# A change to a kernel

A Trainium2 kernel in Tile for eight cores. Each change is traced through the code before it is run; then its result is given, and at the end why.

## The inputs

From the reference program:

~~~python
kernel_name = 'mk_adaln_d1_jaxref_r8_b23a58'
~~~

The reference program's inputs, by name, type and shape, before any split over the cores:

~~~text
L0_attn_x: bfloat16 [2, 2048, 128]
L0_attn_Wi: bfloat16 [384, 128]
L0_attn_conv_w: bfloat16 [192, 1, 4]
L0_attn_conv_b: bfloat16 [192]
L0_attn_Wg: bfloat16 [384, 192]
L0_attn_bg: bfloat16 [384]
L0_attn_forget_base: bfloat16 [192]
L0_attn_Wo: bfloat16 [128, 192]
L0_ffn_centroids: bfloat16 [8, 128]
L0_ffn_ln_g: bfloat16 [8, 128]
L0_ffn_ln_b: bfloat16 [8, 128]
L0_ffn_w1: bfloat16 [8, 128, 512]
L0_ffn_b1: bfloat16 [8, 512]
L0_ffn_w2: bfloat16 [8, 512, 128]
L0_ffn_b2: bfloat16 [8, 128]
L0_c: bfloat16 [2, 128]
L0_wmod: bfloat16 [128, 768]
~~~

## The kernel

This version passes the check below. Parts that the changes do not touch are left out, as marked.

~~~python
import math
import ml_dtypes
import numpy as np
import concourse.bass as bass
import concourse.tile as tile
from concourse import mybir
from concourse.libnrt import ArmIdentity
from concourse.kernels.custom_comms.operand import get_peer_info
F32 = mybir.dt.float32
F16 = mybir.dt.float16
I32 = mybir.dt.int32
BF = mybir.dt.bfloat16
AF = mybir.ActivationFunctionType
OP = mybir.AluOpType
ENG = mybir.EngineType
GROUPS = [list(range(8))]
D = 128
HID = 192
NT = 4
E = 8
FF = 512
EPS = 1e-5
WARM0 = 8
WARM1 = 5
def input_shard_spec():
    return {
        "L0_attn_x": ("core_a", None, None),
        "L0_c": ("core_a", None),
    }
def _core_table():
    t = np.zeros((8, 16), np.float32)
    for r in range(8):
        t[r, 0] = 0.0 if r % 4 == 0 else 1.0
        t[r, 1] = 0.0 if r % 4 == 3 else 1.0
        if r > 0:
            t[r, 2 + r - 1] = 1.0
    return t
def _consts_b():
    t = np.zeros((128, 288), np.float32)
    t[:, 0:128] = np.eye(128)
    t[:, 128:256] = np.triu(np.ones((128, 128)), 1)
    t[:, 256:288] = np.tile(np.arange(8) - 16, 4)[None, :]
    return t.astype(ml_dtypes.bfloat16)
def _consts_16():
    return np.eye(128, dtype=np.float16)
def _consts_f():
    t = np.zeros((128, 296), np.float32)
    t[:, 0:8] = np.arange(8)[None, :] * 128 + np.arange(128)[:, None] - 2048
    t[:, 8:40] = np.tile(np.arange(8, 0, -1), 4)[None, :]
    t[:, 40:168] = np.eye(128)
    t[:, 168:296] = np.eye(128) - 1.0 / 128
    return t
def kernel(tc, ins, outs):
# ... lines 54 to 57 left out
    cent, ln_g, ln_b = ins["L0_ffn_centroids"], ins["L0_ffn_ln_g"], ins["L0_ffn_ln_b"]
    w1, b1, w2, b2 = ins["L0_ffn_w1"], ins["L0_ffn_b1"], ins["L0_ffn_w2"], ins["L0_ffn_b2"]
    c_in, wmod_in = ins["L0_c"], ins["L0_wmod"]
    out = outs[0]
    core_d = nc.inline_tensor(_core_table(), name="core_c")
    cb_d = nc.inline_tensor(_consts_b(), name="consts_b")
    c16_d = nc.inline_tensor(_consts_16(), name="consts_16")
    iota_d = nc.inline_tensor((np.arange(1024) - 2048).astype(np.float16).reshape(1, 1024), name="iota_c")
# ... lines 66 to 68 left out
    with sb_cm as sb, ps_cm as ps, tc.manual_schedule(engines={ENG.PE, ENG.DVE, ENG.Activation, ENG.Pool}):
        V, A, T, G = nc.vector, nc.scalar, nc.tensor, nc.gpsimd
        def S(shape, dt, name):
            return sb.tile(shape, dt, name=name)
        def P(shape, dt, name, tag, bufs):
            return ps.tile(shape, dt, name=name, tag=tag, bufs=bufs)
        pid_s = nc.sync.partition_id()
        off = (pid_s % 4) * 512
        xf = x_in[:, :, :].flatten_outer_dims()
        x_sb = S([128, NT, D], BF, "x_sb")
        xh = S([3, D], BF, "xh")
        hoff = ((pid_s + 3) % 4) * 512 + 509
        core = S([128, 16], F32, "core")
        c_col = S([128, 1], BF, "c_col")
        rf = S([3, 64], BF, "rf")
        rb = S([9, 64], BF, "rb")
        wi = S([128, 4, D], BF, "wi")
        cwb = S([128, HID, 4], BF, "cwb")
        wmod = S([128, 6 * D], BF, "wmod")
        wg = S([128, 3, HID], BF, "wg")
        wo = S([128, HID], BF, "wo")
        cstb = S([128, 288], BF, "cstb")
        id16 = S([128, 128], F16, "id16")
        iota = S([128, 1024], F16, "iota")
        cstf = S([128, 296], F32, "cstf")
        cg = S([24, D], BF, "cg")
        b1r = S([8, FF], BF, "b1r")
        b2r = S([128, E * D], BF, "b2r")
        w1_sb = S([128, E, FF], BF, "w1_sb")
        w2_sb = S([128, E, 4, D], BF, "w2_sb")
        epsc = S([128, 1], F32, "epsc")
        pre0 = S([128, 1], F32, "pre0")
        with nc.allow_non_contiguous_dma(reason="small parameter columns"):
            wiv = Wi[:, :].rearrange("(g r) d -> r g d", r=HID)
            wgv = Wg[:, :].rearrange("(g r) d -> r g d", r=HID)
            A.dma_start(out=rf[:], in_=fb[:].rearrange("(a b) -> a b", b=64))
            A.dma_start(out=wi[:, 0:4:2, :], in_=wiv[0:128])
            nc.sync.dma_start(out=x_sb[:], in_=xf[bass.ds(off, 512), :].rearrange("(p i) d -> p i d", i=NT))
            nc.sync.dma_start(out=xh[:], in_=xf[bass.ds(hoff, 3), :])
            nc.sync.dma_start(out=core[:], in_=core_d[bass.ds(pid_s, 1), :].broadcast_to((128, 16)))
            G.dma_start(out=c_col[:], in_=c_in[0, :].unsqueeze(1))
            G.dma_start(out=cstb[:], in_=cb_d[:, :])
            G.dma_start(out=wmod[:], in_=wmod_in[:, :])
            G.dma_start(out=cwb[:].rearrange("p h k -> p (h k)"), in_=conv_w[:, :, :].rearrange("h o k -> o (h k)").broadcast_to((128, HID * 4)))
            V.memset(epsc[:], EPS)
            A.activation(pre0[:], epsc[:], AF.Softplus)
            A.dma_start(out=wi[0:64, 1:4:2, :], in_=wiv[128:192])
            A.dma_start(out=wi[64:128, 1:4:2, :], in_=wiv[128:192])
            A.dma_start(out=wg[:, 0:2, :], in_=wgv[0:128])
            nc.sync.dma_start(out=rb[0:3], in_=conv_b[:].rearrange("(a b) -> a b", b=64))
            nc.sync.dma_start(out=rb[3:9], in_=bg[:].rearrange("(a b) -> a b", b=64))
            nc.sync.dma_start(out=cstf[:], in_=cf_d[:, :])
            nc.sync.dma_start(out=cg[0:8], in_=cent[:, :])
            nc.sync.dma_start(out=cg[8:16], in_=ln_g[:, :])
            nc.sync.dma_start(out=cg[16:24], in_=ln_b[:, :])
            G.dma_start(out=w1_sb[:], in_=w1[:, :, :].rearrange("e d f -> d e f"))
            nc.sync.dma_start(out=wo[:], in_=Wo[:, :])
            nc.sync.dma_start(out=id16[:], in_=c16_d[:, :])
            nc.sync.dma_start(out=b1r[:], in_=b1[:, :])
            nc.sync.dma_start(out=w2_sb[:], in_=w2[:, :, :].rearrange("e (f c) d -> f e c d", c=4))
            nc.sync.dma_start(out=iota[:], in_=iota_d[:, :].broadcast_to((128, 1024)))
        identb = cstb[:, 0:128]
        utri = cstb[:, 128:256]
        ebase = cstb[:, 256:288]
        ident = cstf[:, 40:168]
        cmat = cstf[:, 168:296]
        zb = S([128, 512], BF, "zb")
        V.memset(zb[:], 0.0)
        one6 = S([128, 1], F32, "one6")
        V.memset(one6[:], 1.0 + 1e-6)
# ... lines 139 to 141 left out
        pay = S([128, 4], F32, "pay")
        V.memset(pay[:], 0.0)
        onesb = S([128, 128], BF, "onesb")
        V.memset(onesb[:], 1.0)
        wgT_t = S([128, 384], F16, "wgT_t")
        V.memset(wgT_t[:], 0.0)
        onesr = S([128, 128], BF, "onesr")
        V.memset(onesr[:], 0.0)
        V.memset(onesr[0:1], 1.0)
        onesr2 = S([128, 128], BF, "onesr2")
        V.memset(onesr2[:], 0.0)
        V.memset(onesr2[0:1], 1.0)
        V.memset(onesr2[32:33], 1.0)
        z16 = S([128, 128], F16, "z16")
        V.memset(z16[:], 0.0)
        lb = S([128, 128], BF, "lb")
        V.memset(lb[:], 0.0)
        V.memset(b2r[:], 0.0)
        nc.sync.dma_start(out=b2r[0:1], in_=b2[:, :].flatten().unsqueeze(0))
        dmy = P([128, 512], F32, "dmy", "y", 1)
        def warm(n, src=None):
            for _ in range(n):
                if src is None:
                    T.matmul(dmy[:], zb[:, 0:128], zb[:], start=True, stop=True)
                else:
                    T.matmul(dmy[:], z16[:], src, start=True, stop=True)
        def tr(dst, src, k):
            T.transpose(dst, src, identb[0:k, 0:k])
        warm(WARM0)
        ra = S([3, 2, 64], F32, "ra")
        A.activation(ra[:], rf[:].unsqueeze(1).broadcast_to((3, 2, 64)), AF.Softplus)
        A.activation(pre0[:], epsc[:], AF.Tanh)
        A.dma_start(out=wg[0:64, 2, :], in_=wgv[128:192, 0])
        A.dma_start(out=wg[64:128, 2, :], in_=wgv[128:192, 1])
        th = S([128, 1], F32, "th")
        A.activation(th[:], c_col[:], AF.Tanh, scale=0.5)
        A.activation(pre0[:], epsc[:], AF.Sqrt)
        sg = S([128, 1], F32, "sg")
        sc = S([128, 1], F32, "sc")
        shl = S([128, 2], BF, "shl")
# ... lines 182 to 187 left out
        V.bn_stats(out=st[0:3, NT, :], in_=xh[:])
        small[0]()
        V.bn_aggr(out=mv[:, 0, :], in_=st[:, 0, :])
        V.bn_aggr(out=mv[:, 1, :], in_=st[:, 1, :])
        small[1]()
        V.bn_aggr(out=mv[:, 2, :], in_=st[:, 2, :])
        V.bn_aggr(out=mv[:, 3, :], in_=st[:, 3, :])
        small[2]()
        V.bn_aggr(out=mv[0:3, NT, :], in_=st[0:3, NT, :])
        r2b = S([9, 2, 64], F32, "r2b")
        small[3]()
        V.tensor_copy(r2b[:], rb[:].unsqueeze(1).broadcast_to((9, 2, 64)))
        wiP = P([128, 4, 128], BF, "wiP", "t", 2)
        for a in range(4):
            tr(wiP[:, a, :], wi[:, a, :], 128)
        warm(WARM1)
        sd1 = S([128, NT + 1], F32, "sd1")
        A.activation(sd1[:], mv[:, :, 1], AF.Sqrt, bias=epsc[:])
        wiT = S([128, 4 * 128], F16, "wiT")
        A.copy(wiT[:], wiP[:].rearrange("p a b -> p (a b)"))
        modp = P([128, 6, 2], F32, "modp", "t", 2)
        for j in range(6):
            T.matmul(modp[:, j, :], wmod[:, j * D:(j + 1) * D], shl[:], start=True, stop=True)
        sh_bc = S([128, 2, 128], BF, "sh_bc")
        G.tensor_scalar(sh_bc[:, 0, :], onesb[:], shl[:, 0:1], None, op0=OP.mult)
# ... lines 213 to 217 left out
        V.tensor_reduce(out=modc[:], in_=modp[:], axis=mybir.AxisListType.X, op=OP.add)
# ... lines 219 to 230 left out
        def wgtr(a):
            tr(gp[:, a * 128:(a + 1) * 128], wg[:, a, 0:128], 128)
            tr(gp2[:, a * 128:(a + 1) * 128], wg[:, a, 128:192], 128)
        wgtr(0)
        wgtr(1)
        for i in range(NT):
            V.tensor_scalar(xn[:, i, :], x_sb[:, i, :], mv[:, i, 0:1], r1[:, i:i + 1], op0=OP.subtract, op1=OP.mult)
            tr(xq[i // 2][:, (i % 2) * 128:(i % 2) * 128 + 128], xn[:, i, :], 128)
            if i == 1:
                V.tensor_scalar(xnh[:], xh[:], mv[0:3, NT, 0:1], r1[0:3, NT:NT + 1], op0=OP.subtract, op1=OP.mult)
                tr(xph[:, 0:3], xnh[:], 3)
        wgtr(2)
        colp = P([128, 12], F32, "colp", "z", 1)
# ... lines 244 to 279 left out
        T.matmul(gP_m[:], wiT[:, 0:128], hT[:, 3:515], start=True, stop=True)
        T.matmul(gP_t[:], wiT[:, 128:256], hT[:, 3:515], start=True, stop=True)
        rowp = P([128, 3, D], F32, "rowp", "t", 2)
        for k in range(2):
            T.matmul(rowp[:].rearrange("p a d -> p (a d)"), sh_bc[:, k, :], wmod[:, 3 * D:6 * D],
                     start=(k == 0), stop=(k == 1))
        rows = S([128, 3, D], F32, "rows")
        A.copy(rows[:], rowp[:])
        sb_bc = rows[:, 0, :]
        cgp = P([128, 24], BF, "cgp", "t", 2)
        tr(cgp[:], cg[:], 24)
        cgT = S([128, 24], F32, "cgT")
        A.copy(cgT[:], cgp[:])
        lnbT = S([128, 8], BF, "lnbT")
        G.tensor_copy(lnbT[:], cgT[:, 16:24])
        fP = [P([128, 512], F32, "fP0", "m", 4), P([128, 512], F32, "fP1", "m", 4), P([128, 512], F32, "fP2", "z", 1)]
        T.matmul(fP[0][:], wgT_m[:, 0:128], u_m[:], start=True, stop=False)
        T.matmul(fP[0][:], wgT_t[:, 0:128], u_t[:], start=False, stop=True)
        T.matmul(fP[1][:], wgT_m[:, 256:384], u_m[:], start=True, stop=False)
        T.matmul(fP[1][:], wgT_t[:, 256:384], u_t[:], start=False, stop=True)
        T.matmul(fP[2][:], wgT_m[:, 128:256], u_m[:], start=True, stop=False)
        T.matmul(fP[2][:], wgT_t[:, 128:256], u_t[:], start=False, stop=True)
        T0 = S([128, 512], F32, "T0")
        T1 = S([128, 512], F32, "T1")
# ... lines 304 to 311 left out
        def clampsign(dst, src, shape, nm):
            p = S(shape, F32, nm + "_p")
            n = S(shape, F32, nm + "_n")
            G.tensor_scalar(p[:], src, 0.25, -0.25, op0=OP.max, op1=OP.add)
            G.tensor_scalar(n[:], src, -0.25, None, op0=OP.min)
            G.tensor_scalar(dst, src, 0.0, 0.5, op0=OP.is_ge, op1=OP.mult)
            G.tensor_tensor(p[:], p[:], n[:], OP.add)
            G.tensor_tensor(dst, dst, p[:], OP.add)
# ... lines 320 to 324 left out
        G.tensor_copy(wos16[:, HID:256], wos16[:, 128:HID])
        wop = P([128, 256], F16, "wop", "t", 2)
        T.transpose(wop[:, 0:128], wos16[:, 0:128], id16[:])
        T.transpose(wop[:, 128:256], wos16[:, 128:256], id16[:])
        sst = S([128, 6], F32, "sst")
        smv = S([128, 2], F32, "smv")
        V.bn_stats(out=sst[:], in_=sb_bc)
        V.bn_aggr(out=smv[:], in_=sst[:])
# ... lines 333 to 342 left out
        G.tensor_tensor(rm[:, 0:128], rm[:, 0:128], cmat, OP.mult)
        rmp = P([128, 17], F32, "rmp", "t", 2)
        T.matmul(rmp[:, 0:9], cmat, rw[:], start=True, stop=True)
        T.matmul(rmp[:, 9:17], modc[:, 3:4].broadcast_to((128, 128)), cgT[:, 0:8], start=True, stop=True)
        gb_bc = S([128, D], F32, "gb_bc")
        clampsign(gb_bc[:], rows[:, 2, :], [128, D], "gb")
        G.tensor_tensor(b2r[0:1].rearrange("p (e d) -> p e d", e=E), b2r[0:1].rearrange("p (e d) -> p e d", e=E),
                        gb_bc[0:1].unsqueeze(1).broadcast_to((1, E, D)), OP.mult)
        for e in range(E):
            G.tensor_tensor(w2_sb[:, e], w2_sb[:, e], gb_bc[:].unsqueeze(1).broadcast_to((128, 4, D)), OP.mult)
        allo = [S([128, 7, D], BF, "allo%d" % i) for i in range(NT)]
        for i in range(NT):
            G.memset(allo[i][:], 0.0)
        w1s = S([128, E, FF], BF, "w1s")
        def scale_w1(es):
            for e in es:
                V.tensor_scalar(w1s[:, e, :], w1_sb[:, e, :], cgT[:, 8 + e:9 + e], None, op0=OP.mult)
        scale_w1(range(0, 8))
        a2_m = S([128, 512], F32, "a2_m")
        a2_t = S([64, 512], F32, "a2_t")
        Ah_m = S([128, 2, 512], F16, "Ah_m")
        Ac_m, hl_m = Ah_m[:, 0, :], Ah_m[:, 1, :]
        hA_t = S([128, 512], F16, "hA_t")
        V.tensor_tensor(a2_m[:], al_m[:], al_m[:], OP.mult)
        V.tensor_tensor_scan(Ac_m, al_m[:], zb[:], 1.0, OP.mult, OP.add)
        V.tensor_tensor(a2_t[:], al_t[:], al_t[:], OP.mult)
        be_m = S([128, 512], F16, "be_m")
        be_t = S([64, 512], F16, "be_t")
        A.activation(be_m[:], a2_m[:], AF.Sqrt, scale=-1.0, bias=one6[:])
        A.activation(be_t[:], a2_t[:], AF.Sqrt, scale=-1.0, bias=one6[0:64])
        iu_m = S([128, 512], F16, "iu_m")
        iu_t = S([64, 512], F16, "iu_t")
        V.scalar_tensor_tensor(iu_m[:], T2[:], 1.0, u_m[:], op0=OP.add, op1=OP.mult)
        V.scalar_tensor_tensor(iu_t[:], T1[64:128, :], 1.0, u_t[64:128, :], op0=OP.add, op1=OP.mult)
        V.tensor_tensor_scan(hA_t[64:128, :], al_t[:], zb[0:64, :], 1.0, OP.mult, OP.add)
        warm(7, u_m[:])
        b1p = P([128, 4, 8], BF, "b1p", "t", 2)
        for c in range(4):
            tr(b1p[:, c, :], b1r[:, c::4], 8)
        b1x = P([128, 4, 8], F32, "b1x", "t", 2)
        for e in range(E):
            for c in range(4):
                T.matmul(b1x[:, c, e:e + 1], w1_sb[:, e, c::4], lnbT[:, e:e + 1], start=True, stop=True)
        xt_m = S([128, 512], F16, "xt_m")
        xt_t = S([64, 512], F16, "xt_t")
        warm(7, T2[:])
        V.tensor_tensor(xt_m[:], iu_m[:], be_m[:], OP.mult)
        V.tensor_tensor_scan(hl_m, al_m[:], xt_m[:], 0.0, OP.mult, OP.add)
        V.tensor_tensor(xt_t[:], iu_t[:], be_t[:], OP.mult)
        V.tensor_tensor_scan(hA_t[0:64, :], al_t[:], xt_t[:], 0.0, OP.mult, OP.add)
        g_m = S([128, 512], F16, "g_m")
        g_t = S([128, 512], F16, "g_t")
        A.activation(g_m[:], gP_m[:], AF.Gelu)
        A.activation(g_t[:], gP_t[:], AF.Gelu)
        woT = S([128, 256], F16, "woT")
        A.copy(woT[:], wop[:])
        rmps = S([128, 17], F32, "rmps")
        A.copy(rmps[:], rmp[:])
        A.copy(rm[:, 128:137], rmps[:, 0:9])
        A.activation(pre0[:], epsc[:], AF.Sqrt)
        warm(7, iu_m[:])
        warm(3, xt_m[:])
        b1s = S([128, 4, 8], F32, "b1s")
        b1sb = S([128, E, 4], BF, "b1sb")
        nb1 = S([128, E, 4], F32, "nb1")
        A.copy(b1s[:], b1p[:])
        V.tensor_copy(pay[:, 0:2], Ah_m[:, :, 511])
        V.tensor_copy(pay[64:128, 2:3], hA_t[64:128, 511:512])
        V.tensor_copy(pay[64:128, 3:4], hA_t[0:64, 511:512])
        payp = P([4, 128], F32, "payp", "t", 2)
        T.transpose(payp[:], pay[:], ident)
        payr = S([4, 128], F32, "payr")
        V.tensor_scalar(payr[:], payp[:], core[0:4, 1:2], None, op0=OP.mult)
        rec = S([32, 128], F32, "rec")
        with tc.collective(replica_groups=GROUPS, shared_outs=[rec[:]], sems=1, stream="carry") as cc:
            (recv,) = cc.sems
            inc = cc.remote_dma_broadcast_einops(rec[:], payr[:], remote_sem=recv, repeat="R p f -> S (R p) f")
            cc.wait_inc(recv, inc, acquire=[rec[:]])
        gh_m = S([128, 512], F16, "gh_m")
        gA_m = S([128, 512], F16, "gA_m")
        ght = S([128, 512], F16, "ght")
        V.tensor_tensor(gh_m[:], g_m[:], hl_m, OP.mult)
        V.tensor_tensor(gA_m[:], g_m[:], Ac_m, OP.mult)
        V.tensor_tensor(ght[:], g_t[:], hA_t[:], OP.mult)
        V.tensor_tensor(b1s[:], b1x[:], b1s[:], OP.add)
        V.tensor_copy(b1sb[:].rearrange("p e c -> p c e"), b1s[:])
        V.tensor_scalar(nb1[:], b1sb[:], -1.0, None, op0=OP.mult)
        def tk(t, i):
            return t[:].rearrange("c (p i) -> c p i", i=NT)[:, :, i]
        zT = P([128, NT, 128], F32, "zT", "m", 4)
        def perm(t):
            return t[:].rearrange("c (p i) -> c i p", i=NT)
        zP = [P([128, 2, D], F32, "zP0", "z", 1), P([128, 2, D], F32, "zP1", "m", 4)]
        for j in range(2):
            T.matmul(zP[j][:], identb, x_sb[:, 2 * j:2 * j + 2, :], start=True, stop=False)
            for q in range(2):
                T.matmul(zP[j][:, q, :], tk(gh_m, 2 * j + q), woT[:, 0:128], start=False, stop=False)
        T.matmul(zT[:], woT[:, 0:128], perm(gh_m), start=True, stop=False)
        for i in range(NT):
            T.matmul(zT[:, i, :], x_sb[:, i, :], identb, start=False, stop=False)
        lbp = P([32, 128], BF, "lbp", "t", 2)
        tr(lbp[:], b1sb[:].rearrange("p e c -> p (e c)"), 128)
        A.copy(lb[0:32], lbp[:])
        recp = P([128, 32], F32, "recp", "t", 2)
        T.transpose(recp[:], rec[:], ident[0:32, 0:32])
# ... lines 448 to 450 left out
        V.tensor_tensor_scan(pre[:].rearrange("p a b -> p (a b)"), recT[:, 0].rearrange("p a b -> p (a b)"),
                             recT[:, 1].rearrange("p a b -> p (a b)"), 0.0, OP.mult, OP.add)
        V.tensor_tensor(pre[:], pre[:], core[:, 2:10].unsqueeze(1).broadcast_to((128, 2, 8)), OP.mult)
        hin = S([128, 2], F32, "hin")
        V.tensor_reduce(out=hin[:], in_=pre[:], axis=mybir.AxisListType.X, op=OP.add)
        woh = S([128, D], F16, "woh")
        A.activation(woT[64:128, 128:256], woT[64:128, 128:256], AF.Copy, scale=hin[64:128, 1:2])
        V.tensor_scalar(woh[:], woT[:, 0:128], hin[:, 0:1], None, op0=OP.mult)
        T.matmul(zT[:], woh[:], perm(gA_m), start=False, stop=False)
        T.matmul(zT[:], woT[:, 128:256], perm(ght), start=False, stop=True)
        for j in range(2):
            for q in range(2):
                T.matmul(zP[j][:, q, :], tk(gA_m, 2 * j + q), woh[:], start=False, stop=False)
            for q in range(2):
                T.matmul(zP[j][:, q, :], tk(ght, 2 * j + q), woT[:, 128:256], start=False, stop=(q == 1))
        zTs = S([128, NT, 128], F32, "zTs")
        A.copy(zTs[:], zT[:])
        def z(i):
            return zP[i // 2][:, i % 2, :]
# ... lines 470 to 477 left out
        for i in range(NT):
            T.matmul(aP[i // 2][:, i % 2, :], zTs[:, i, :], rm[:], start=True, stop=True)
        for i in range(NT):
            V.bn_stats(out=st2[:, i, :], in_=z(i))
            if i:
                V.bn_aggr(out=mv2[:, i - 1, :], in_=st2[:, i - 1, :])
        V.bn_stats(out=st3[:, 0, :], in_=aP[0][:, 0, 0:D])
        V.bn_aggr(out=mv2[:, 3, :], in_=st2[:, 3, :])
        A.activation(sd2[:], mv2[:, :, 1], AF.Sqrt, bias=epsc[:])
        for j in range(2):
            A.copy(x1[:, 2 * j:2 * j + 2, :], zP[j][:])
        V.bn_stats(out=st3[:, 1, :], in_=aP[0][:, 1, 0:D])
        V.bn_aggr(out=mv3[:, 0, :], in_=st3[:, 0, :])
        V.bn_stats(out=st3[:, 2, :], in_=aP[1][:, 0, 0:D])
        V.reciprocal(r2[:], sd2[:])
        V.bn_aggr(out=mv3[:, 1, :], in_=st3[:, 1, :])
        aff = S([128, NT, E], F32, "aff")
        for j in range(2):
            V.tensor_tensor(aff[:, 2 * j:2 * j + 2, :], aP[j][:, :, 128:136],
                            r2[:, 2 * j:2 * j + 2].unsqueeze(2).broadcast_to((128, 2, E)), OP.mult)
        V.bn_stats(out=st3[:, 3, :], in_=aP[1][:, 1, 0:D])
        V.tensor_tensor(aff[:], aff[:], rmps[:, 9:17].unsqueeze(1).broadcast_to((128, NT, E)), OP.add)
        V.bn_aggr(out=mv3[:, 2, :], in_=st3[:, 2, :])
        V.bn_aggr(out=mv3[:, 3, :], in_=st3[:, 3, :])
        mx = S([128, NT], F32, "mx")
        V.tensor_reduce(out=mx[:], in_=aff[:], axis=mybir.AxisListType.X, op=OP.max)
        t3 = S([128, NT], F32, "t3")
        V.tensor_tensor(t3[:], mv3[:, :, 1], r2[:], OP.mult)
        ohb = S([128, NT, E], BF, "ohb")
        V.tensor_tensor(ohb[:], aff[:], mx[:].unsqueeze(2).broadcast_to((128, NT, E)), OP.is_ge)
        for j in range(2):
            V.tensor_tensor(t3[:, 2 * j:2 * j + 2], t3[:, 2 * j:2 * j + 2], aP[j][:, :, 136], OP.add)
# ... lines 510 to 516 left out
        slp = P([128, 40], F32, "slp", "y", 1)
        T.matmul(slp[:, 0:32], onesb[:], ebase, start=True, stop=False)
        T.matmul(slp[:, 0:32], utri, ohf, start=False, stop=False)
        T.matmul(slp[:, 8:32], onesb[:], ohf[:, 0:24], start=False, stop=False)
        T.matmul(slp[:, 16:32], onesb[:], ohf[:, 0:16], start=False, stop=False)
        T.matmul(slp[:, 24:32], onesb[:], ohf[:, 0:8], start=False, stop=True)
        for i in range(NT):
            T.matmul(slp[:, 32:40], onesb[:], ohb[:, i, :], start=(i == 0), stop=(i == NT - 1))
# ... lines 525 to 527 left out
        def mod2(i):
            V.scalar_tensor_tensor(h2[:, i, :], aP[i // 2][:, i % 2, 0:D], r2[:, i:i + 1], sb_bc, op0=OP.mult, op1=OP.add)
        def norm3(i):
            V.tensor_scalar(xn3[:, i, :], h2[:, i, :], mu3[:, i:i + 1], r3[:, i:i + 1], op0=OP.subtract, op1=OP.mult)
# ... lines 532 to 536 left out
        slot = S([128, NT], F32, "slot")
        V.tensor_reduce(out=slot[:], in_=slm[:], axis=mybir.AxisListType.X, op=OP.min)
# ... lines 539 to 541 left out
        mod2(3)
        norm3(0)
        for i in (1, 2, 3):
            A.activation(xn3[:, i, :], h2[:, i, :], AF.Identity, scale=r3[:, i:i + 1], bias=nmr[:, i:i + 1])
        ea = S([128, NT], F32, "ea")
        A.activation(ea[:], mx[:], AF.Tanh, scale=0.5)
        DV = (1, 3, 5)
        bxp = P([1, 4, D], F32, "bxp", "t", 2)
        for k, e in enumerate(DV):
            for c in range(4):
                T.matmul(bxp[:, k, :], b1sb[:, e, c:c + 1], w2_sb[:, e, c, :], start=(c == 0), stop=(c == 3))
        gh2 = S([128, NT, D], F32, "gh2")
        res = S([128, NT, D], F32, "res")
        alp = S([128, NT], F32, "alp")
        slot16 = S([128, NT], F16, "slot16")
        cnt = S([128, 1], I32, "cnt")
        xs = S([128, 1024], BF, "xs")
        A.copy(b2r[32:33].rearrange("p (k t d) -> p k t d", t=2, d=D)[:, 0:3, 1, :], bxp[:, 0:3, :])
        for h in range(2):
            xsP = P([128, 512], F32, "xsP", "t", 2)
            for i in range(NT):
                pm = sb.tile([128, 512], BF, name="pm", bufs=8)
                (G if h == 1 and i == NT - 1 else V).tensor_scalar(pm[:], iota[:, h * 512:(h + 1) * 512], slot[:, i:i + 1], None, op0=OP.is_equal)
                T.matmul(xsP[:], xn3[:, i, :], pm[:], start=(i == 0), stop=(i == NT - 1))
            A.copy(xs[:, h * 512:(h + 1) * 512], xsP[:])
            if h == 0:
                V.tensor_copy(slot16[:], slot[:])
                V.tensor_scalar(alp[:], ea[:], 0.5, 0.5, op0=OP.mult, op1=OP.add)
                V.tensor_reduce(out=cnt[:], in_=slp[:, 32:40], axis=mybir.AxisListType.X, op=OP.max)
                srP = P([128, 512], F32, "srP", "z", 1)
                for i in range(NT):
                    T.matmul(srP[:, i * 128:(i + 1) * 128], slot16[:, i:i + 1].broadcast_to((128, 128)), id16[:],
                             start=True, stop=True)
        sr = S([128, 512], F16, "sr")
        pts = [S([128, 512], BF, "pt%d" % e) for e in range(E)]
        ys = S([128, E, D], BF, "ys")
        hps, hcs, ysP = {}, {}, {}
        def up(e):
            hps[e] = P([128, 4, 128], F32, "hp", "m", 4)
            if e not in DV:
                T.matmul(hps[e][:], lb[:], identb[:, 4 * e:4 * e + 4].unsqueeze(2).broadcast_to((128, 4, 128)),
                         start=True, stop=False)
            for c in range(4):
                if e in DV:
                    T.matmul(hps[e][:, c, :], w1s[:, e, c::4], xs[:, e * 128:(e + 1) * 128], start=True, stop=True)
                else:
                    T.matmul(hps[e][:, c, :], w1s[:, e, c::4], xs[:, e * 128:(e + 1) * 128], start=False, stop=(c == 3))
            hcs[e] = sb.tile([128, 4, 128], BF, name="hc", bufs=8)
            if e in DV:
                V.tensor_tensor(hcs[e][:], hps[e][:], nb1[:, e, :].unsqueeze(2).broadcast_to((128, 4, 128)), OP.max)
            else:
                A.activation(hcs[e][:], hps[e][:], AF.Relu)
        def down(e):
            k = e // 2
            if e % 2 == 0:
                ysP[k] = P([128, 2, D], F32, "ysP", "t", 2)
                T.matmul(ysP[k][:].rearrange("p e d -> p (e d)"), onesr2[:], b2r[:, k * 256:(k + 1) * 256],
                         start=True, stop=False)
            for c in range(4):
                T.matmul(ysP[k][:, e % 2, :], hcs[e][:, c, :], w2_sb[:, e, c, :], start=False, stop=(c == 3 and e % 2 == 1))
            if e % 2:
                (A.copy if k in (0, 2) else V.tensor_copy)(ys[:, 2 * k:2 * k + 2, :], ysP[k][:])
        def pt(e):
            V.tensor_scalar(pts[e][:], sr[:], cstf[:, e:e + 1], None, op0=OP.is_equal)
        oP = [P([128, 2, D], F32, "oP0", "z", 1), P([128, 2, D], F32, "oP1", "y", 1)]
        def back(i, es, last):
            for e in es:
                T.matmul(oP[i // 2][:, i % 2, :], pts[e][:, i * 128:(i + 1) * 128], ys[:, e, :], start=False,
                         stop=(last and e == es[-1] and i % 2 == 1))
        up(0)
        A.copy(sr[:], srP[:])
        for e in (7, 6):
            G.tensor_scalar(pts[e][:], sr[:], cstf[:, e:e + 1], None, op0=OP.is_equal)
        G.tensor_tensor(gh2[:], h2[:], gb_bc[:].unsqueeze(1).broadcast_to((128, NT, D)), OP.mult)
        G.tensor_tensor(res[:], gh2[:], x1[:], OP.add)
        up(1)
        pt(0)
# ... lines 619 to 632 left out
        for j in range(2):
            T.matmul(oP[j][:].rearrange("p i d -> p (i d)"), zb[:, 0:128], zb[:, 0:256], start=True, stop=False)
        down(4)
        up(7)
        for i in range(NT):
            back(i, (0, 1, 2, 3), False)
        down(5)
        down(6)
        down(7)
        for i in range(NT):
            back(i, (4, 5), False)
        for i in range(NT):
            back(i, (6, 7), True)
        cmax = nc.values_load(cnt[0:1, 0:1], min_val=0, max_val=512)
        with tc.If(cmax > 128):
            x3p = P([128, NT, 128], BF, "x3p", "t", 2)
            for i in range(NT):
                tr(x3p[:, i, :], xn3[:, i, :], 128)
            x3T = S([128, NT * 128], BF, "x3T")
            nc.vector.tensor_copy(x3T[:], x3p[:].rearrange("d i p -> d (i p)"))
# ... lines 653 to 656 left out
            ohb32 = S([128, NT, E], F32, "ohb32")
            V.tensor_tensor(ohb32[:], ohd[:], m2[:].unsqueeze(2).broadcast_to((128, NT, E)), OP.is_equal)
            acc = S([128, NT, D], F32, "acc")
            nc.vector.memset(acc[:], 0.0)
            for e in range(E):
                hcs = []
                for c in range(4):
                    hp = P([128, 512], F32, "hpd", "m", 4)
                    nc.tensor.matmul(hp[:], w1s[:, e, c::4], x3T[:], start=True, stop=True)
                    hc = sb.tile([128, 512], BF, name="hcd", bufs=4)
                    nc.vector.tensor_scalar(hc[:], hp[:], b1s[:, c, e:e + 1], 0.0, op0=OP.add, op1=OP.max)
                    hcs.append(hc)
                op_ = P([128, NT, D], F32, "op_", "t", 2)
                for i in range(NT):
                    for c in range(4):
                        nc.tensor.matmul(op_[:, i, :], hcs[c][:, i * 128:(i + 1) * 128], w2_sb[:, e, c, :],
                                         start=(c == 0), stop=False)
                    nc.tensor.matmul(op_[:, i, :], onesr[:], b2r[:, e * D:(e + 1) * D], start=False, stop=True)
                for i in range(NT):
                    nc.vector.scalar_tensor_tensor(acc[:, i, :], op_[:, i, :], ohb32[:, i, e:e + 1], acc[:, i, :],
                                                   op0=OP.mult, op1=OP.add)
            for j in range(2):
                V.tensor_copy(oP[j][:], acc[:, 2 * j:2 * j + 2, :])
        fins = [S([128, D], BF, "fin%d" % i) for i in range(NT)]
        for i in range(NT):
            V.scalar_tensor_tensor(fins[i][:], oP[i // 2][:, i % 2, :], alp[:, i:i + 1], res[:, i, :], op0=OP.mult, op1=OP.add)
        place = {}
        for k in range(128):
            a = ArmIdentity(k, n=128)
            place[a.logical] = a.pa
        with tc.collective(replica_groups=GROUPS, shared_outs=[a[:] for a in allo], sems=NT, stream="gather") as cc:
            recvs = cc.sems
            for arm in tc.SwitchCoreId([ENG.Pool], n=128):
                r = arm.logical % 8
                base = arm.logical - r
                if r == 0:
                    cc.wait_entry_barrier(synchronizes=[a[:] for a in allo])
                    total = 0
                    for q in range(1, 8):
                        total += bin(get_peer_info(place[base + q], arm.pa).peer_dma_mask).count("1")
                    for i in range(NT):
                        cc.wait_inc(recvs[i], total, acquire=[allo[i][:]])
                else:
                    pi = get_peer_info(arm.pa, place[base])
                    for i in range(NT):
                        cc.remote_dma(allo[i][:, r - 1, :], fins[i][:], remote_sem=recvs[i], pid=pi.peer_pid,
                                      routing_id=pi.peer_routing_id, dma_engine_mask=pi.peer_dma_mask)
        ov = out[:, :, :].flatten_outer_dims().rearrange("(r p i) d -> p r i d", p=128, i=NT)
        for i in range(NT):
            nc.sync.dma_start(out=ov[:, 0, i, :], in_=fins[i][:])
        for i in range(NT):
            nc.sync.dma_start(out=ov[:, 1:8, i, :], in_=allo[i][:])
~~~

## The check

Each version is built for the chip and then run in the instruction-level simulator with its race detector on. The run must end, and the outputs must be finite and agree with the reference within bounds. A version can fail by a data race, a semaphore race, a deadlock, NaN or inf, wrong values, a read of memory that it has not written, or a refusal by the build. The simulator fills memory that was never written with NaN and refuses most reads of bytes that still belong to an earlier tile. Tile gives a tile its slot at its first write; tiles of one tag take their slots in the order in which the code first writes them, while other ready work may be reordered; a deadlock over slots is found when the kernel is built.

## Change 1, to the kernel above

~~~diff
--- before.py
+++ after.py
@@ -22,6 +22,7 @@
 EPS = 1e-5
 WARM0 = 8
 WARM1 = 5
+WARM2 = 6
 def input_shard_spec():
     return {
         "L0_attn_x": ("core_a", None, None),
@@ -75,6 +76,7 @@
         pid_s = nc.sync.partition_id()
         off = (pid_s % 4) * 512
         xf = x_in[:, :, :].flatten_outer_dims()
+        DV = (1, 3, 5)
         x_sb = S([128, NT, D], BF, "x_sb")
         xh = S([3, D], BF, "xh")
         hoff = ((pid_s + 3) % 4) * 512 + 509
@@ -93,7 +95,7 @@
         cstf = S([128, 296], F32, "cstf")
         cg = S([24, D], BF, "cg")
         b1r = S([8, FF], BF, "b1r")
-        b2r = S([128, E * D], BF, "b2r")
+        b2r = S([8, D], BF, "b2r")
         w1_sb = S([128, E, FF], BF, "w1_sb")
         w2_sb = S([128, E, 4, D], BF, "w2_sb")
         epsc = S([128, 1], F32, "epsc")
@@ -103,28 +105,31 @@
             wgv = Wg[:, :].rearrange("(g r) d -> r g d", r=HID)
             A.dma_start(out=rf[:], in_=fb[:].rearrange("(a b) -> a b", b=64))
             A.dma_start(out=wi[:, 0:4:2, :], in_=wiv[0:128])
+            A.dma_start(out=wi[0:64, 1:4:2, :], in_=wiv[128:192])
             nc.sync.dma_start(out=x_sb[:], in_=xf[bass.ds(off, 512), :].rearrange("(p i) d -> p i d", i=NT))
             nc.sync.dma_start(out=xh[:], in_=xf[bass.ds(hoff, 3), :])
             nc.sync.dma_start(out=core[:], in_=core_d[bass.ds(pid_s, 1), :].broadcast_to((128, 16)))
+            G.dma_start(out=cstb[:], in_=cb_d[:, :])
             G.dma_start(out=c_col[:], in_=c_in[0, :].unsqueeze(1))
-            G.dma_start(out=cstb[:], in_=cb_d[:, :])
+            G.dma_start(out=wi[64:128, 1:4:2, :], in_=wiv[128:192])
             G.dma_start(out=wmod[:], in_=wmod_in[:, :])
             G.dma_start(out=cwb[:].rearrange("p h k -> p (h k)"), in_=conv_w[:, :, :].rearrange("h o k -> o (h k)").broadcast_to((128, HID * 4)))
+            G.dma_start(out=wg[:, 0:2, :], in_=wgv[0:128])
+            G.dma_start(out=wg[0:64, 2, :], in_=wgv[128:192, 0])
+            G.dma_start(out=wg[64:128, 2, :], in_=wgv[128:192, 1])
             V.memset(epsc[:], EPS)
             A.activation(pre0[:], epsc[:], AF.Softplus)
-            A.dma_start(out=wi[0:64, 1:4:2, :], in_=wiv[128:192])
-            A.dma_start(out=wi[64:128, 1:4:2, :], in_=wiv[128:192])
-            A.dma_start(out=wg[:, 0:2, :], in_=wgv[0:128])
             nc.sync.dma_start(out=rb[0:3], in_=conv_b[:].rearrange("(a b) -> a b", b=64))
             nc.sync.dma_start(out=rb[3:9], in_=bg[:].rearrange("(a b) -> a b", b=64))
             nc.sync.dma_start(out=cstf[:], in_=cf_d[:, :])
             nc.sync.dma_start(out=cg[0:8], in_=cent[:, :])
             nc.sync.dma_start(out=cg[8:16], in_=ln_g[:, :])
             nc.sync.dma_start(out=cg[16:24], in_=ln_b[:, :])
-            G.dma_start(out=w1_sb[:], in_=w1[:, :, :].rearrange("e d f -> d e f"))
+            nc.sync.dma_start(out=w1_sb[:], in_=w1[:, :, :].rearrange("e d f -> d e f"))
             nc.sync.dma_start(out=wo[:], in_=Wo[:, :])
             nc.sync.dma_start(out=id16[:], in_=c16_d[:, :])
             nc.sync.dma_start(out=b1r[:], in_=b1[:, :])
+            nc.sync.dma_start(out=b2r[:], in_=b2[:, :])
             nc.sync.dma_start(out=w2_sb[:], in_=w2[:, :, :].rearrange("e (f c) d -> f e c d", c=4))
             nc.sync.dma_start(out=iota[:], in_=iota_d[:, :].broadcast_to((128, 1024)))
         identb = cstb[:, 0:128]
@@ -145,19 +150,16 @@
         V.memset(onesb[:], 1.0)
         wgT_t = S([128, 384], F16, "wgT_t")
         V.memset(wgT_t[:], 0.0)
-        onesr = S([128, 128], BF, "onesr")
-        V.memset(onesr[:], 0.0)
-        V.memset(onesr[0:1], 1.0)
-        onesr2 = S([128, 128], BF, "onesr2")
-        V.memset(onesr2[:], 0.0)
-        V.memset(onesr2[0:1], 1.0)
-        V.memset(onesr2[32:33], 1.0)
+        b2g = S([128, D], BF, "b2g")
+        V.memset(b2g[:], 0.0)
+        b2x = S([128, D], BF, "b2x")
+        V.memset(b2x[:], 0.0)
+        bz = S([128, 3, 4, 8], BF, "bz")
+        V.memset(bz[:], 0.0)
         z16 = S([128, 128], F16, "z16")
         V.memset(z16[:], 0.0)
         lb = S([128, 128], BF, "lb")
         V.memset(lb[:], 0.0)
-        V.memset(b2r[:], 0.0)
-        nc.sync.dma_start(out=b2r[0:1], in_=b2[:, :].flatten().unsqueeze(0))
         dmy = P([128, 512], F32, "dmy", "y", 1)
         def warm(n, src=None):
             for _ in range(n):
@@ -171,8 +173,6 @@
         ra = S([3, 2, 64], F32, "ra")
         A.activation(ra[:], rf[:].unsqueeze(1).broadcast_to((3, 2, 64)), AF.Softplus)
         A.activation(pre0[:], epsc[:], AF.Tanh)
-        A.dma_start(out=wg[0:64, 2, :], in_=wgv[128:192, 0])
-        A.dma_start(out=wg[64:128, 2, :], in_=wgv[128:192, 1])
         th = S([128, 1], F32, "th")
         A.activation(th[:], c_col[:], AF.Tanh, scale=0.5)
         A.activation(pre0[:], epsc[:], AF.Sqrt)
@@ -346,13 +346,8 @@
         T.matmul(rmp[:, 9:17], modc[:, 3:4].broadcast_to((128, 128)), cgT[:, 0:8], start=True, stop=True)
         gb_bc = S([128, D], F32, "gb_bc")
         clampsign(gb_bc[:], rows[:, 2, :], [128, D], "gb")
-        G.tensor_tensor(b2r[0:1].rearrange("p (e d) -> p e d", e=E), b2r[0:1].rearrange("p (e d) -> p e d", e=E),
-                        gb_bc[0:1].unsqueeze(1).broadcast_to((1, E, D)), OP.mult)
-        for e in range(E):
-            G.tensor_tensor(w2_sb[:, e], w2_sb[:, e], gb_bc[:].unsqueeze(1).broadcast_to((128, 4, D)), OP.mult)
-        allo = [S([128, 7, D], BF, "allo%d" % i) for i in range(NT)]
-        for i in range(NT):
-            G.memset(allo[i][:], 0.0)
+        G.tensor_tensor(b2g[0:8], b2r[:], gb_bc[0:8], OP.mult)
+        allo = [S([128, 7, 2 * D], BF, "allo%d" % i) for i in range(2)]
         w1s = S([128, E, FF], BF, "w1s")
         def scale_w1(es):
             for e in es:
@@ -364,7 +359,11 @@
         Ac_m, hl_m = Ah_m[:, 0, :], Ah_m[:, 1, :]
         hA_t = S([128, 512], F16, "hA_t")
         V.tensor_tensor(a2_m[:], al_m[:], al_m[:], OP.mult)
+        woT = S([128, 256], F16, "woT")
+        V.tensor_copy(woT[:], wop[:])
         V.tensor_tensor_scan(Ac_m, al_m[:], zb[:], 1.0, OP.mult, OP.add)
+        rmps = S([128, 17], F32, "rmps")
+        V.tensor_copy(rmps[:], rmp[:])
         V.tensor_tensor(a2_t[:], al_t[:], al_t[:], OP.mult)
         be_m = S([128, 512], F16, "be_m")
         be_t = S([64, 512], F16, "be_t")
@@ -376,13 +375,11 @@
         V.scalar_tensor_tensor(iu_t[:], T1[64:128, :], 1.0, u_t[64:128, :], op0=OP.add, op1=OP.mult)
         V.tensor_tensor_scan(hA_t[64:128, :], al_t[:], zb[0:64, :], 1.0, OP.mult, OP.add)
         warm(7, u_m[:])
-        b1p = P([128, 4, 8], BF, "b1p", "t", 2)
+        b1x = P([128, 4, 8], F32, "b1x", "t", 2)
         for c in range(4):
-            tr(b1p[:, c, :], b1r[:, c::4], 8)
-        b1x = P([128, 4, 8], F32, "b1x", "t", 2)
-        for e in range(E):
-            for c in range(4):
-                T.matmul(b1x[:, c, e:e + 1], w1_sb[:, e, c::4], lnbT[:, e:e + 1], start=True, stop=True)
+            T.matmul(b1x[:, c, :], b1r[:, c::4], identb[0:8, 0:8], start=True, stop=False)
+            for e in range(E):
+                T.matmul(b1x[:, c, e:e + 1], w1_sb[:, e, c::4], lnbT[:, e:e + 1], start=False, stop=(e == E - 1))
         xt_m = S([128, 512], F16, "xt_m")
         xt_t = S([64, 512], F16, "xt_t")
         warm(7, T2[:])
@@ -394,18 +391,12 @@
         g_t = S([128, 512], F16, "g_t")
         A.activation(g_m[:], gP_m[:], AF.Gelu)
         A.activation(g_t[:], gP_t[:], AF.Gelu)
-        woT = S([128, 256], F16, "woT")
-        A.copy(woT[:], wop[:])
-        rmps = S([128, 17], F32, "rmps")
-        A.copy(rmps[:], rmp[:])
         A.copy(rm[:, 128:137], rmps[:, 0:9])
         A.activation(pre0[:], epsc[:], AF.Sqrt)
-        warm(7, iu_m[:])
-        warm(3, xt_m[:])
+        warm(4, xt_m[:])
         b1s = S([128, 4, 8], F32, "b1s")
         b1sb = S([128, E, 4], BF, "b1sb")
         nb1 = S([128, E, 4], F32, "nb1")
-        A.copy(b1s[:], b1p[:])
         V.tensor_copy(pay[:, 0:2], Ah_m[:, :, 511])
         V.tensor_copy(pay[64:128, 2:3], hA_t[64:128, 511:512])
         V.tensor_copy(pay[64:128, 3:4], hA_t[0:64, 511:512])
@@ -418,15 +409,21 @@
             (recv,) = cc.sems
             inc = cc.remote_dma_broadcast_einops(rec[:], payr[:], remote_sem=recv, repeat="R p f -> S (R p) f")
             cc.wait_inc(recv, inc, acquire=[rec[:]])
+        for e in range(E):
+            G.tensor_tensor(w2_sb[:, e], w2_sb[:, e], gb_bc[:].unsqueeze(1).broadcast_to((128, 4, D)), OP.mult)
+        for a in allo:
+            G.memset(a[:], 0.0)
         gh_m = S([128, 512], F16, "gh_m")
         gA_m = S([128, 512], F16, "gA_m")
         ght = S([128, 512], F16, "ght")
         V.tensor_tensor(gh_m[:], g_m[:], hl_m, OP.mult)
         V.tensor_tensor(gA_m[:], g_m[:], Ac_m, OP.mult)
         V.tensor_tensor(ght[:], g_t[:], hA_t[:], OP.mult)
-        V.tensor_tensor(b1s[:], b1x[:], b1s[:], OP.add)
+        V.tensor_copy(b1s[:], b1x[:])
         V.tensor_copy(b1sb[:].rearrange("p e c -> p c e"), b1s[:])
         V.tensor_scalar(nb1[:], b1sb[:], -1.0, None, op0=OP.mult)
+        for k, e in enumerate(DV):
+            V.tensor_copy(bz[:, k, :, e], b1sb[:, e, :])
         def tk(t, i):
             return t[:].rearrange("c (p i) -> c p i", i=NT)[:, :, i]
         zT = P([128, NT, 128], F32, "zT", "m", 4)
@@ -545,18 +542,19 @@
             A.activation(xn3[:, i, :], h2[:, i, :], AF.Identity, scale=r3[:, i:i + 1], bias=nmr[:, i:i + 1])
         ea = S([128, NT], F32, "ea")
         A.activation(ea[:], mx[:], AF.Tanh, scale=0.5)
-        DV = (1, 3, 5)
-        bxp = P([1, 4, D], F32, "bxp", "t", 2)
+        bxp = P([8, D], F32, "bxp", "t", 2)
         for k, e in enumerate(DV):
             for c in range(4):
-                T.matmul(bxp[:, k, :], b1sb[:, e, c:c + 1], w2_sb[:, e, c, :], start=(c == 0), stop=(c == 3))
+                T.matmul(bxp[:], bz[:, k, c, :], w2_sb[:, e, c, :], start=(k == 0 and c == 0), stop=(k == 2 and c == 3))
+        dmy2 = P([128, 512], F32, "dmy2", "z", 1)
+        for _ in range(WARM2):
+            T.matmul(dmy2[:], zb[:, 0:128], zb[:], start=True, stop=True)
         gh2 = S([128, NT, D], F32, "gh2")
         res = S([128, NT, D], F32, "res")
         alp = S([128, NT], F32, "alp")
         slot16 = S([128, NT], F16, "slot16")
         cnt = S([128, 1], I32, "cnt")
         xs = S([128, 1024], BF, "xs")
-        A.copy(b2r[32:33].rearrange("p (k t d) -> p k t d", t=2, d=D)[:, 0:3, 1, :], bxp[:, 0:3, :])
         for h in range(2):
             xsP = P([128, 512], F32, "xsP", "t", 2)
             for i in range(NT):
@@ -566,6 +564,7 @@
             A.copy(xs[:, h * 512:(h + 1) * 512], xsP[:])
             if h == 0:
                 V.tensor_copy(slot16[:], slot[:])
+                V.tensor_tensor(b2x[0:8], bxp[:], b2g[0:8], OP.add)
                 V.tensor_scalar(alp[:], ea[:], 0.5, 0.5, op0=OP.mult, op1=OP.add)
                 V.tensor_reduce(out=cnt[:], in_=slp[:, 32:40], axis=mybir.AxisListType.X, op=OP.max)
                 srP = P([128, 512], F32, "srP", "z", 1)
@@ -595,10 +594,9 @@
             k = e // 2
             if e % 2 == 0:
                 ysP[k] = P([128, 2, D], F32, "ysP", "t", 2)
-                T.matmul(ysP[k][:].rearrange("p e d -> p (e d)"), onesr2[:], b2r[:, k * 256:(k + 1) * 256],
-                         start=True, stop=False)
+            T.matmul(ysP[k][:, e % 2, :], identb[:, e:e + 1].broadcast_to((128, 128)), b2x[:], start=True, stop=False)
             for c in range(4):
-                T.matmul(ysP[k][:, e % 2, :], hcs[e][:, c, :], w2_sb[:, e, c, :], start=False, stop=(c == 3 and e % 2 == 1))
+                T.matmul(ysP[k][:, e % 2, :], hcs[e][:, c, :], w2_sb[:, e, c, :], start=False, stop=(c == 3))
             if e % 2:
                 (A.copy if k in (0, 2) else V.tensor_copy)(ys[:, 2 * k:2 * k + 2, :], ysP[k][:])
         def pt(e):
@@ -671,20 +669,20 @@
                     for c in range(4):
                         nc.tensor.matmul(op_[:, i, :], hcs[c][:, i * 128:(i + 1) * 128], w2_sb[:, e, c, :],
                                          start=(c == 0), stop=False)
-                    nc.tensor.matmul(op_[:, i, :], onesr[:], b2r[:, e * D:(e + 1) * D], start=False, stop=True)
+                    nc.tensor.matmul(op_[:, i, :], identb[:, e:e + 1].broadcast_to((128, 128)), b2g[:], start=False, stop=True)
                 for i in range(NT):
                     nc.vector.scalar_tensor_tensor(acc[:, i, :], op_[:, i, :], ohb32[:, i, e:e + 1], acc[:, i, :],
                                                    op0=OP.mult, op1=OP.add)
             for j in range(2):
                 V.tensor_copy(oP[j][:], acc[:, 2 * j:2 * j + 2, :])
-        fins = [S([128, D], BF, "fin%d" % i) for i in range(NT)]
-        for i in range(NT):
-            V.scalar_tensor_tensor(fins[i][:], oP[i // 2][:, i % 2, :], alp[:, i:i + 1], res[:, i, :], op0=OP.mult, op1=OP.add)
+        fins = [S([128, 2, D], BF, "fin%d" % i) for i in range(2)]
+        for i in range(NT):
+            V.scalar_tensor_tensor(fins[i // 2][:, i % 2, :], oP[i // 2][:, i % 2, :], alp[:, i:i + 1], res[:, i, :], op0=OP.mult, op1=OP.add)
         place = {}
         for k in range(128):
             a = ArmIdentity(k, n=128)
             place[a.logical] = a.pa
-        with tc.collective(replica_groups=GROUPS, shared_outs=[a[:] for a in allo], sems=NT, stream="gather") as cc:
+        with tc.collective(replica_groups=GROUPS, shared_outs=[a[:] for a in allo], sems=2, stream="gather") as cc:
             recvs = cc.sems
             for arm in tc.SwitchCoreId([ENG.Pool], n=128):
                 r = arm.logical % 8
@@ -694,15 +692,15 @@
                     total = 0
                     for q in range(1, 8):
                         total += bin(get_peer_info(place[base + q], arm.pa).peer_dma_mask).count("1")
-                    for i in range(NT):
+                    for i in range(2):
                         cc.wait_inc(recvs[i], total, acquire=[allo[i][:]])
                 else:
                     pi = get_peer_info(arm.pa, place[base])
-                    for i in range(NT):
-                        cc.remote_dma(allo[i][:, r - 1, :], fins[i][:], remote_sem=recvs[i], pid=pi.peer_pid,
+                    for i in range(2):
+                        cc.remote_dma(allo[i][:, r - 1, :], fins[i][:].rearrange("p i d -> p (i d)"), remote_sem=recvs[i], pid=pi.peer_pid,
                                       routing_id=pi.peer_routing_id, dma_engine_mask=pi.peer_dma_mask)
         ov = out[:, :, :].flatten_outer_dims().rearrange("(r p i) d -> p r i d", p=128, i=NT)
-        for i in range(NT):
-            nc.sync.dma_start(out=ov[:, 0, i, :], in_=fins[i][:])
-        for i in range(NT):
-            nc.sync.dma_start(out=ov[:, 1:8, i, :], in_=allo[i][:])
+        for j in range(2):
+            nc.sync.dma_start(out=ov[:, 0, 2 * j:2 * j + 2, :], in_=fins[j][:])
+        for j in range(2):
+            nc.sync.dma_start(out=ov[:, 1:8, 2 * j:2 * j + 2, :], in_=allo[j][:].rearrange("p r (i d) -> p r i d", d=D))
~~~

### Trace

1. The diff, in order.
 - `WARM2 = 6`; `DV` is defined earlier.
 - `b2r` becomes [8,128].
 - DMAs: part of `wi` and all of `wg` move to the Pool queue, `w1_sb` moves to sync, `b2r` is loaded on sync.
 - `onesr`, `onesr2` go; `b2g`, `b2x`, `bz` come, each memset.
 - Pool: `b2g[0:8]` replaces the in-place scaling of `b2r`. The `w2_sb` scaling and the `allo` memsets move behind the carry collective. `allo` becomes two [128,7,256] tiles.
 - `woT`, `rmps` are copied by DVE, earlier. `b1p` goes; `b1x` starts from a bias matmul. Warm matmuls are cut.
 - `b1s` is a plain copy; `bz` is filled.
 - `bxp` becomes [8,128]; `dmy2` is added on tag "z"; `b2x` is formed in the h==0 block.
 - `down` and the fallback take a row-selecting bias matmul.
 - `fins` becomes two tiles, with two semaphores and two remote DMAs per sender; the output DMAs are regrouped.

2. DMAs. `wi` is still covered: `wi[:, 0:4:2, :]`, then partitions 0–63 and 64–127 of 1:4:2. `wg` still gets slices 0:2 and both halves of slice 2. The Trainium skill says a casting DMA must be issued from GpSimd, so can `w1_sb` move to sync? The dtype of `w1` is in no printed line of the kernel. `w2`, `cent`, `Wo` and `b1` are loaded into BF tiles on sync, so those are BF inputs; nothing printed sets `w1` apart. `b2r[:]` from `b2[:, :]` is [8,128] on both sides. A small doubt remains on `w1` alone.

3. SBUF: `b2r` shrinks by 1792 bytes per partition and the two ones tiles free 512; the new tiles take 256+256+192. `allo` is 4·7·256 = 7168 before and 2·7·512 = 7168 after. There is no growth.

4. Tag "t", two slots. First writes run wop, rmp, b1x, payp, lbp, recp. b1x needs wop freed by `V.tensor_copy(woT[:], wop[:])`; payp needs rmp freed by `V.tensor_copy(rmps[:], rmp[:])`; lbp needs b1x freed by `V.tensor_copy(b1s[:], b1x[:])`. Can DVE stall on PE while PE stalls on DVE? The woT copy waits for the wop transposes, the rmps copy for the rmp matmuls. Both precede b1x on PE, and the printed operands (`wos16`, `cmat`, `cgT`, `modc`) are made earlier. `rw` is written in omitted lines, but those precede the matmul. No cycle is visible. `A.copy(rm[:, 128:137], rmps[:, 0:9])` and the ACT scaling of `woT[64:128, 128:256]` both come after the new DVE writers.

5. b1x accumulation. For c=0, `T.matmul(b1x[:, c, :], b1r[:, c::4], identb[0:8, 0:8], start=True, ...)` has lhsT [8,128], rhs [8,8], out [128,8]: the transposed bias. Eight one-column matmuls with start=False add to it. At c=1 the start clears bits over the whole bank; does that hurt columns 0–7? The Trainium skill states only bits are cleared, not data, and c=0's group has issued its last matmul. c=3 ends the same way, with columns 24–31. The sum equals the old b1x + b1p.

6. bz and bxp. `bz[:, k, :, e]` is [128,4] at stride 8, filled from `b1sb[:, e, :]`; the rest is zero. The twelve matmuls form one group, start at k=0,c=0 and stop at k=2,c=3. lhsT is [128,8], rhs [128,128], out [8,128]. Row e gets Σc b1sb[e,c]·w2 for e = 1, 3, 5, and zero elsewhere, which is the old correction indexed by expert. `w2_sb` is scaled on Pool earlier in program order, so Tile orders bxp behind that write.

7. bxp's release. xsP of h=0 takes the other slot; xsP of h=1 needs one of the two freed, xsP of h=0 by its `A.copy` or bxp by `V.tensor_tensor(b2x[0:8], bxp[:], b2g[0:8], OP.add)`. DVE reaches it after four `pm` writes and `slot16`. `pm` has eight slots for seven DVE and one Pool writes, so DVE does not block there. PE runs bxp, dmy2, xsP0, srP, xsP1; from DVE srP needs only slot16, which precedes. No cycle. The add has one PSUM input, which DVE may take, and both inputs start at partition 0.

8. Tag "z", one slot: zP0, then dmy2, srP, oP0. dmy2 waits for zP0's readers, the bn_stats and `A.copy(x1...)`, all earlier in the code. It is one bank, 512 fp32, never read, and freed after six matmuls. srP then waits on PE work already issued. Closed.

9. Bias selection. lhsT = `identb[:, e:e+1].broadcast_to((128, 128))` is 1 only at k=e, so every output row equals row e of `b2x`. Rows 8–127 of `b2x` and `b2g` are memset to zero, so no NaN enters. In `down(0)` the start covers half 0 and stop falls at c=3; `down(1)` starts half 1, clearing bits only, after half 0's group is done. `down(7)` on ysP[3] is alike. DV experts give relu−b1, and `b2x` restores b1·w2 plus b2. The fallback applies the full relu and rightly uses `b2g`. `gb_bc[0:8]` holds equal rows, since `rows` comes from the broadcast columns of `sh_bc`.

10. Can a sender's write land in core 0's `allo` before the memset, now that the memset follows the carry? The gather declares both tiles in `shared_outs`, and its entry barrier is named on `allo`. A collective issues ready signals that its peers wait for, and the memsets precede that collective in program order. The carry's sends have no explicit barrier call either, so a send's wait is the collective's own; this rests on that mechanism rather than on a printed line.

11. Gather counts. Each of seven senders does one remote DMA per semaphore, i = 0, 1, and `total` sums mask bits for q=1..7, so each semaphore's count matches. Shapes: `allo[i][:, r - 1, :]` is [128,256] and `fins[i]` flattens to [128,256]; r=1 writes slice 0, r=7 slice 6. On output, `ov[:, 0, 2j:2j+2, :]` is [128,2,128] against `fins[j]`, and `ov[:, 1:8, 2j:2j+2, :]` is [128,7,2,128] against the split `allo[j]`. Final writes set `fins[i // 2][:, i % 2, :]` for i=0..3, filling both tiles.

12. Forecast. No step reached a certain fault. The riskiest new access is the later `allo` memset against remote writes, closed by `shared_outs=[a[:] for a in allo]` with its entry barrier; the sync load of `w1` is the next. A pass is expected.

Verdict before the run: it passes the check (chance of passing: 83 in 100).

### Result

The version passed the check.

## Why change 1 passed

A near version deadlocked:

~~~text
concourse.bass_interp.DeadlockException: Deadlock detected!
Tile payp_486 (needed by I-487, InstMatmult from kernel.py::406) is waiting for a slot of tag 't' of pool 'ps' (bufs=2); all of that tag's slots are held by b1p_419, b1x_424.
If the tiles on a line above must be live at the same time, raise bufs= for their tag or give some of them another tag.
Core 0, ins I-489, InstTensorScalarPtr from kernel.py::408 deadlocked waiting for instruction I-487, InstMatmult from kernel.py::406 to complete in instruction I-489
[cut]
~~~

From that version to this one:

~~~diff
--- before.py
+++ after.py
@@ -376,11 +376,9 @@
         V.tensor_tensor_scan(hA_t[64:128, :], al_t[:], zb[0:64, :], 1.0, OP.mult, OP.add)
         warm(7, u_m[:])
-        b1p = P([128, 4, 8], BF, "b1p", "t", 2)
+        b1x = P([128, 4, 8], F32, "b1x", "t", 2)
         for c in range(4):
-            tr(b1p[:, c, :], b1r[:, c::4], 8)
-        b1x = P([128, 4, 8], F32, "b1x", "t", 2)
-        for e in range(E):
-            for c in range(4):
-                T.matmul(b1x[:, c, e:e + 1], w1_sb[:, e, c::4], lnbT[:, e:e + 1], start=True, stop=True)
+            T.matmul(b1x[:, c, :], b1r[:, c::4], identb[0:8, 0:8], start=True, stop=False)
+            for e in range(E):
+                T.matmul(b1x[:, c, e:e + 1], w1_sb[:, e, c::4], lnbT[:, e:e + 1], start=False, stop=(e == E - 1))
         xt_m = S([128, 512], F16, "xt_m")
         xt_t = S([64, 512], F16, "xt_t")
@@ -422,6 +420,5 @@
         V.tensor_tensor(gA_m[:], g_m[:], Ac_m, OP.mult)
         V.tensor_tensor(ght[:], g_t[:], hA_t[:], OP.mult)
-        V.tensor_copy(b1s[:], b1p[:])
-        V.tensor_tensor(b1s[:], b1x[:], b1s[:], OP.add)
+        V.tensor_copy(b1s[:], b1x[:])
         V.tensor_copy(b1sb[:].rearrange("p e c -> p c e"), b1s[:])
         V.tensor_scalar(nb1[:], b1sb[:], -1.0, None, op0=OP.mult)
~~~

The easiest place to break was tag "t" with two slots, between the bias work and `payp`. In the near version `b1p` and `b1x` were two tiles of that tag. Both their readers, `V.tensor_copy(b1s[:], b1p[:])` and `V.tensor_tensor(b1s[:], b1x[:], b1s[:], OP.add)`, stood on DVE after `V.tensor_scalar(payr[:], payp[:], ...)`. `payp` is the third tile, so its transpose waited for a slot. DVE, whose order is fixed by the manual schedule, waited at the `payr` product for that transpose, and the copies that would free a slot lay behind it. The message says so: `payp_486` waits, the slots "held by b1p_419, b1x_424", and I-489 waits for I-487.

In this version the transposed bias is the opening matmul of each `b1x` group, `T.matmul(b1x[:, c, :], b1r[:, c::4], identb[0:8, 0:8], start=True, stop=False)`. Only `b1x` holds a slot across `payp`; the other comes from `rmp`, whose reader `V.tensor_copy(rmps[:], rmp[:])` is earlier on DVE. By the first write of `lbp` both slots are released: the `payr` product has read `payp`, and `lbp` transposes `b1sb`, which DVE makes after `V.tensor_copy(b1s[:], b1x[:])`.

The sums stay right because the four groups in the bank run one after another: by the Trainium skill a start clears written bits, not data. The rule is the two slots in the code and the message.

On a chip. No chip run of this version is shown, and a pass in the simulator leaves that open.

The trace in hindsight. The forecast was right. Step 4 decided it: it listed the first writes on "t" and gave `b1x` and `payp` the DVE copies that free their slots. Step 5 closed the new accumulation. One clause of step 4 is inexact: `lbp` does not need the slot of `b1x`, since the `payr` product, earlier on DVE, frees that of `payp`; it comes after the `b1s` copy because its input `b1sb` does. Step 4 also rested on left-out lines, for `rw` and the wop sources. Step 10 rested partly on a presumed mechanism for the sends' ordering; the pass shows no race reported there. Step 2's doubt about the dtype of `w1` is settled for the build: the sync load was accepted. Step 4 did not say that `payp` could be the third tile while DVE waits on it, which is what the near version shows.

To carry over. When readers of PSUM tiles move between engines or later in a manually scheduled order, count the tiles of that tag alive at each new first write, and check that the read freeing a slot does not stand behind an instruction waiting for the new tile.
